# A change to a kernel

A Trainium2 kernel in raw Bass. Each change is traced through the code before it is run; then its result is given, and at the end why.

## The inputs

From the reference program:

~~~python
kernel_name = 'mk_seq_preln_d1_jaxref_r8_daf3a8'
~~~

The reference program's inputs, by name, type and shape:

~~~text
L0_attn_x: float32 [1, 2048, 256]
L0_attn_global_tokens: float32 [1, 16, 256]
L0_attn_ln_scale: float32 [256]
L0_attn_ln_bias: float32 [256]
L0_attn_Wq: float32 [256, 256]
L0_attn_Wk: float32 [256, 256]
L0_attn_Wv: float32 [256, 256]
L0_attn_Wo: float32 [256, 256]
L0_ffn_gate_w: float32 [64, 256]
L0_ffn_w_gate: float32 [64, 176, 256]
L0_ffn_w_up: float32 [64, 176, 256]
L0_ffn_w_down: float32 [64, 256, 176]
L0_ffn_sh_gate: float32 [352, 256]
L0_ffn_sh_up: float32 [352, 256]
L0_ffn_sh_down: float32 [256, 352]
~~~

## The kernel

This version passes the check below. Parts that the changes do not touch are left out, as marked.

~~~python
from contextlib import ExitStack
import concourse.bass as bass
from concourse import mybir
F32 = mybir.dt.float32
BF16 = mybir.dt.bfloat16
I32 = mybir.dt.int32
U32 = mybir.dt.uint32
ALU = mybir.AluOpType
ACT = mybir.ActivationFunctionType
AX = mybir.AxisListType
P = 128
T, D = 2048, 256
NT = T // P
DC = D // P
# ... lines 15 to 22 left out
EX, TOPK, F, FS = 64, 6, 176, 352
CAP = 2 * ((T * TOPK + EX - 1) // EX)
MAIN = 256
TPE = CAP // P
FT = F - P
W1C = 2 * P + 64 + FT
META = D
ROW = 272
ZW = 2176
ZN = EX * P * ROW // (P * ZW)
LN_EPS = 1e-5
SM_SCALE = float(HD) ** -0.5
NEG = -1e30
BIG = 1 << 15
# ... lines 37 to 42 stand in the diff
NQ = NT // 4
WARM = (10, 3, 2)
PIECES = ((0, 1), (1, 3), (4, 4), (8, 4), (12, 4))
NORMED = (0, 1, NQ, 2 * NQ)
BY_DVE = range(2, 6)
FSP = FC * P
class Step:
    def __init__(self, off, i=None, coef=0):
        self.off, self.i, self.coef = off, i, coef
    def __add__(self, n):
        return Step(self.off + n, self.i, self.coef)
    def __sub__(self, n):
        return self + -n
    def times(self, per, n=0):
        const = per * self.off + n
        return const if self.i is None else self.i * (per * self.coef) + const
    def turn(self, per, n=0, ring=UN):
        const = per * (self.off // ring) + n
        return const if self.i is None else self.i * (per * self.coef // ring) + const
# ... lines 62 to 67 stand in the diff
    def first(self, n=1):
        return self.i is None and self.off < n
def build(nc, x, glob, ln_s, ln_b, wq, wk, wv, wo, gate, w1, w2, shg, shu, shd, out):
    rows = nc.dram_tensor("expert_rows", (EX * CAP, ROW), F32, kind="Internal").ap()
    acc_a = nc.dram_tensor("acc_a", (T, D), F32, kind="Internal").ap()
    acc_b = nc.dram_tensor("acc_b", (T, D), F32, kind="Internal").ap()
    with ExitStack() as ctx:
        def sb(name, shape, dt=F32):
            return ctx.enter_context(nc.sbuf_tensor(name, shape, dt))
        def sem(name):
            return ctx.enter_context(nc.semaphore(name))
        def sem2(name, n=2):
            return [sem(f"{name}{j}") for j in range(n)]
        PS = ctx.enter_context(nc.psum_tensor("PS", [P, 8, 512], F32))
# ... lines 82 to 91 left out
        iota_e = sb("iota_e", [P, EX])
# ... lines 93 to 95 left out
        wq_s, wk_s, wv_s, wo_s = (sb(n, [P, DC, D]) for n in ("wq_s", "wk_s", "wv_s", "wo_s"))
        gate_s = sb("gate_s", [P, DC, EX])
        shg_s = sb("shg_s", [P, DC, FSP])
        shu_s = sb("shu_s", [P, DC, FSP])
        shd_s = sb("shd_s", [P, 3, D])
        XN = sb("XN", [P, 2, D])
# ... lines 102 to 121 left out
        SMX = sb("SMX", [P, NT * D])
        SM = SMX[:, 0:2 * H * NK].rearrange("p (t h k) -> p t h k", t=2, h=H)
        XA = SMX[:, :].rearrange("p (t d) -> p t d", t=NT)
# ... lines 125 to 127 left out
        AO = sb("AO", [P, 2, D])
        AOT = sb("AOT", [P, 2, DC, P])
        X1 = sb("X1", [P, NT, D])
# ... lines 131 to 133 left out
        gexp = sb("gexp", [P, EX])
# ... lines 135 to 141 left out
        hot = sb("hot", [P, 2, TOPK, EX], BF16)
        half = sb("half", [P, TOPK // 2, EX], BF16)
        hotp = sb("hotp", [P, TOPK, EX])
        M = sb("M", [P, 2, EX], BF16)
        Macc = sb("Macc", [P, EX], BF16)
# ... lines 147 to 149 left out
        slot = sb("slot", [P, UN, TOPK], I32)
        cmaxf = sb("cmaxf", [P, 1])
        cmax = sb("cmax", [P, 1], I32)
        TH = sb("TH", [P, FC, P])
        SG1 = sb("SG1", [P, FC, P])
        SH = sb("SH", [P, FC, P])
        TH2 = sb("TH2", [P, FC, 2 * P])
        SG2 = sb("SG2", [P, FC, 2 * P])
        SH2 = sb("SH2", [P, FC, 2 * P])
        W1 = sb("W1", [P, UN, DC, W1C])
        W2 = sb("W2", [P, UN, 2, D])
# ... lines 161 to 169 stand in the diff
        zero = sb("zero", [P, ZW])
        XB = sb("XB", [P, NT, D])
        gkv_loaded, wq_loaded = sem("gkv_loaded"), sem("wq_loaded")
        ln_loaded, wog_loaded = sem("ln_loaded"), sem("wog_loaded")
        ident_ready, mask_ready = sem("ident_ready"), sem("mask_ready")
        sh_loaded = sem("sh_loaded")
        init_done = sem("init_done")
        dconst = sem("dconst")
        zero_ready, tile_zeroed = sem("zero_ready"), sem2("tile_zeroed", TPE)
        glob_done, glob_evac, glob_values = sem("glob_done"), sem("glob_evac"), sem("glob_values")
        x_loaded = sem2("x_loaded", len(PIECES))
# ... lines 181 to 188 left out
        vw_loaded = sem2("vw_loaded", UN)
# ... lines 190 to 201 left out
        slot_ready, slot_stored = sem("slot_ready"), sem2("slot_stored", UN)
        cnt_done, cmax_ready = sem("cnt_done"), sem("cmax_ready")
# ... lines 204 to 208 left out
        sh_mul, shd_done, sh_add = sem("sh_mul"), sem("shd_done"), sem("sh_add")
        a_ready, b_ready = sem("a_ready"), sem("b_ready")
        ew_loaded = sem2("ew_loaded", UN)
        idx_ready = sem("idx_ready")
        xg_loaded = sem2("xg_loaded", UN)
        dve_e = sem("dve_e")
        et_done, et_evac = sem("et_done"), sem("et_evac")
        gu_done, gt_done = sem("gu_done"), sem("gt_done")
        silu_ready, h_ready = sem("silu_ready"), sem("h_ready")
        dn_done, y_ready = sem("dn_done"), sem("y_ready")
        y_stored = sem2("y_stored", UN)
# ... lines 220 to 227 stand in the diff
        PT_ps = PS[0:NK, 0:4, :].rearrange("p g (j q) -> p g j q", j=NJ)
        AOT_ps = PS[:, 4, 0:D].rearrange("p (c q) -> p c q", c=DC)
        XT_ps = PS[:, 4, D:2 * D].rearrange("p (c q) -> p c q", c=DC)
        O_ps = PS[:, 4, 0:H * HV].rearrange("p (h v) -> p h v", h=H)
        X2T_ps = PS[:, 5, 0:D].rearrange("p (c q) -> p c q", c=DC)
        gate_ps = PS[:, 5, D:D + EX]
        pos_ps = PS[:, 5, D + EX:D + 2 * EX]
        cnt_ps = PS[:, 5, D + 2 * EX:D + 3 * EX]
        down_ps = PS[:, 6, 0:D]
        V_ps = PS[:, 6, 0:D]
        WO_ps = PS[:, 6, D:2 * D]
        last_pos_ps = PS[:, 6, 0:EX]
        u_ps = PS[:, 6, 0:FSP].rearrange("p (f t) -> p f t", f=FC)
        Q_ps = PS[:, 7, 0:D].rearrange("p (c q) -> p c q", c=DC)
        K_ps = PS[:, 7, D:2 * D].rearrange("p (c q) -> p c q", c=DC)
        g_ps = PS[:, 7, 0:FSP].rearrange("p (f t) -> p f t", f=FC)
        LB, LP, LC, LD, LE, LF = 1, 2, 3, 4, 5, 6
        def steps(step):
            for j in range(max(LP + NT + NPAIR + 1, NT + LF)):
                step(j)
        def normed(b):
            return sum(first <= b for first in NORMED)
# ... lines 250 to 253 left out
        def pair_halves():
            yield 0, slice(0, 2)
            yield 1, slice(2, FC)
        def pair_ps(first, h):
            n = (2 - h) * 2 * P
            return PS[:, first + h, 0:n].rearrange("p (f t) -> p f t", t=2 * P)
        def pair_home(p):
            return (SG2, 6) if p in (NPAIR - 1, NPAIR + 1) else (SH2, 7)
# ... lines 262 to 281 stand in the diff
        def zero_piece(engine, t, k):
            dst = rows.rearrange("(e t p) r -> t e (p r)", t=TPE, p=P)[t].rearrange("e (h w) -> e h w", h=2)
            return engine.dma_start(dst[:, :, k * ZW:(k + 1) * ZW], zero[:, :])
        @block.sync
        def _(sp):
            def piece(q):
                t, n = PIECES[q]
                sp.dma_start(X1[:, t:t + n, :], x[t * P:(t + n) * P, :].rearrange("(t p) d -> p t d", p=P))\
                  .then_inc(x_loaded[q], 16)
            piece(0)
            sp.dma_start(lns[:, 0, :], ln_s).then_inc(ln_loaded, 16)
            sp.dma_start(lns[:, 1, :], ln_b).then_inc(ln_loaded, 16)
# ... lines 294 to 296 left out
            for dst, src in ((wo_s, wo), (gate_s, gate)):
                sp.dma_start(dst[:, :, :], src.rearrange(chunk, p=P)).then_inc(wog_loaded, 16)
            sp.dma_start(shg_s[:, :, 0:FS], shg.rearrange(chunk, p=P)).then_inc(sh_loaded, 16)
            sp.dma_start(shu_s[:, :, 0:FS], shu.rearrange(chunk, p=P)).then_inc(sh_loaded, 16)
            sp.dma_start(shd_s[:, 0:2, :], shd[0:2 * P, :].rearrange(chunk, p=P)).then_inc(sh_loaded, 16)
            sp.dma_start(shd_s[0:FS - 2 * P, 2, :], shd[2 * P:FS, :]).then_inc(sh_loaded, 16)
            def weights(e, j):
                sp.dma_start(W1[:, j], w1[bass.ds(e, 1)].rearrange("e p c n -> p (e c) n")).then_inc(ew_loaded[j], 16)
                sp.dma_start(W2[:, j, 0, :], w2[bass.ds(e, 1), 0:P].rearrange("e p n -> p (e n)")).then_inc(ew_loaded[j], 16)
                for t in range(2):
                    sp.dma_start(W2[64 * t:64 * t + FT, j, 1, :], w2[bass.ds(e, 1), P:F].rearrange("e p n -> p (e n)"))\
                      .then_inc(ew_loaded[j], 16)
            slots = rows.rearrange("(e s) r -> e s r", e=EX)
            def expert_rows(e, j, first, nt):
                sp.dma_start(XG[:, j, 0:nt, :], slots[bass.ds(e, 1), first * P:(first + nt) * P, :].rearrange("e (p t) r -> p (e t) r", t=nt))\
                  .then_inc(xg_loaded[j], 16)
            def step(s):
                a = s
                if live(a):
                    sp.wait_ge(v_evac, a + 1)
                    if a >= UN:
                        sp.wait_ge(pv_done, RG * (a - UN + 1))
                    v = a % UN
                    sp.dma_start(VW[WIN:WK, v, 0], VS[0:BLK, a % UN]).then_inc(vw_loaded[v], 16)
                    sp.dma_start(VW[0:WK, v, 1], VS[BLK - WIN:P, a % UN]).then_inc(vw_loaded[v], 16)
                    if a > 0:
                        sp.dma_start(VW[0:WIN, v, 0], VS[P - WIN:P, (a - 1) % UN]).then_inc(vw_loaded[v], 16)
                if s == LF + 2:
                    for j in range(UN):
                        weights(j, j)
            steps(step)
            n0 = MAIN // P
            sp.wait_ge(routed, 1)
            for j in range(UN):
                expert_rows(j, j, 0, n0)
            sp.wait_ge(cmax_ready, 1)
            most = sp.value_load(cmax[0:1, 0:1], min_val=0, max_val=T)
            with sp.Fori(0, EX // UN - 1) as i:
                for j in range(UN):
                    hold(sp, et_done, i * UN + (j + 1))
                    hold(sp, idx_ready, i * UN + (j + 1))
                    expert_rows(i * UN + (j + UN), j, 0, n0)
                    hold(sp, dn_done, i * UN + (j + 1))
                    weights(i * UN + (j + UN), j)
            with sp.If(most > MAIN):
                with sp.Fori(0, EX // UN) as i:
                    for j in range(UN):
                        hold(sp, idx_ready, i * UN + (EX - UN + j + 1))
                        hold(sp, dn_done, i * UN + (EX - UN + j + 1))
                        expert_rows(i * UN + j, j, n0, TPE - n0)
                        weights(i * UN + j, j)
                sp.wait_ge(ew_loaded[0], 64)
            with sp.Else():
                sp.wait_ge(ew_loaded[0], 64)
            def tokens(v, q):
                n = T // 4
                return v[q * n:(q + 1) * n, :].rearrange("(t p) d -> p t d", p=P)
            sp.wait_ge(b_closed, 1)
# ... lines 355 to 361 stand in the diff
        def _(pe):
            def warm(n):
                for _ in range(n):
                    pe.matmul(PS[0:WK, 5, 0:P], ident[:, 0:WK], ident[:, :], start=True, stop=True)
            pe.wait_ge(ident_ready, 1)
            warm(WARM[0])
            def global_keys():
                pe.wait_ge(gkv_loaded, 16 * 3)
                for c in range(DC):
                    for d in range(DC):
                        mm = pe.matmul(PS[:, 0, c * G:(c + 1) * G], wk_s[:, d, c * P:(c + 1) * P], gT[:, d, :],
                                       start=(d == 0), stop=(d == DC - 1))
                mm.then_inc(glob_done, 1)
            def global_values():
                for d in range(DC):
                    mm = pe.matmul(PS[WK:NK, 5, 0:D], gT[:, d, :], wv_s[:, d, :], start=(d == 0), stop=(d == DC - 1),
# ... lines 378 to 393 left out
            def step(s):
                a, b1, b2, c, d1, d2, e1, e2 = (s - k for k in (0, LB, LP, LC, LD, LE, LE, LF))
                if live(b1):
# ... lines 397 to 403 left out
                    for half in range(2):
                        for k in range(DC):
                            for w in range(NB):
                                for g in (2 * half, 2 * half + 1):
                                    r = slice(32 * g, 32 * g + 32)
# ... lines 409 to 422 left out
                if live(a):
# ... lines 424 to 438 left out
                    elif a < LP:
# ... lines 440 to 475 left out
                if live(a) or live(c):
# ... lines 477 to 480 left out
                    if early(e2):
                        pe.wait_ge(sh_add, e2 + 1)
# ... lines 483 to 514 left out
                if early(e1):
                    pe.wait_ge(v_evac, min(a + 1, NT))
                    pe.wait_ge(x1_ready, min(c + 1, NT))
                    if early(e2):
                        pe.wait_ge(sh_add, e2 + 1)
# ... lines 520 to 565 left out
            def pair_down(p):
# ... lines 567 to 569 left out
                else:
                    pe.wait_ge(sh_add, NL + 2 * min(p, NPAIR))
# ... lines 572 to 631 left out
            first, second = ([v] for v in pair_halves())
# ... lines 633 to 646 left out
            pair_up(0, first)
# ... lines 648 to 652 left out
            pair_up(1, first)
# ... lines 654 to 668 left out
                pair_up(p, pair_halves())
                if p < NPAIR - 1:
                    pair_down(p - 1)
            pe.wait_ge(cmax_ready, 1)
            most = pe.value_load(cmax[0:1, 0:1], min_val=0, max_val=T)
            def experts(base, nt):
# ... lines 675 to 685 stand in the diff
                    j, q = e.slot, e.odd
                    pe.wait_ge(ew_loaded[j], e.turn(64, 64 + base * 64 // UN))
                    pe.wait_ge(et_evac, e.times(1, base + 1))
                    if base or not e.first(2):
                        pe.wait_ge(h_ready, e.times(2, 2 * base - 2))
                    for u in range(2):
                        for d in range(DC):
# ... lines 693 to 738 stand in the diff
            pair_down(NPAIR)
            pair_up(NPAIR + 1, pair_halves())
            pair_down(NPAIR + 1)
        @block.scalar
        def _(act):
            chunk = "(c p) n -> p c n"
            for dst, src in ((gT, glob), (wk_s, wk), (wv_s, wv)):
# ... lines 746 to 750 left out
            def normalise(a):
# ... lines 752 to 755 left out
                act.activation(XN[:, a % 2, :], X1[:, a, :], ACT.Identity,
                               bias=shift1[:, a:a + 1], scale=scale1[:, a:a + 1]).then_inc(xn_ready, 1)
            normalise(0)
            def globals_in():
                act.wait_ge(glob_done, 1)
                gk = PS[:, 0, 0:DC * G].rearrange("p (c g) -> p c g", c=DC)
# ... lines 762 to 771 left out
            def pt_copies(b, first):
                for n in (first, first + 1):
# ... lines 774 to 777 left out
            def queries_keys(a):
# ... lines 779 to 781 left out
                for e in range(2):
                    act.mul(QT[:, a % 2, :, :, e, :], Q_ps.rearrange("p c (k q) -> p c k q", k=NB), parity[:, e:e + 1])
# ... lines 784 to 790 left out
            def step(s):
                a, b1, b2, c, d1, d2, e1 = (s - k for k in (0, LB, LP, LC, LD, LE, LE))
                if s == LF + 1:
                    na = T // P * D // 4
# ... lines 795 to 861 left out
            for s in range(NT + 1):
                step(s)
# ... lines 864 to 898 left out
            act.wait_ge(cmax_ready, 1)
            most = act.value_load(cmax[0:1, 0:1], min_val=0, max_val=T)
            def experts(base, nt):
                n = nt * P
                def silus(e):
                    q = e.odd
                    act.wait_ge(gu_done, e.times(1, base + 1))
                    if base or not e.first(2):
# ... lines 907 to 926 stand in the diff
                experts(EX, TPE - MAIN // P)
                act.wait_ge(cmax_ready, 1)
            with act.Else():
                act.wait_ge(cmax_ready, 1)
            for p in range(NPAIR, NPAIR + NTP):
                for h, fs in pair_halves():
# ... lines 933 to 935 left out
                    elif p > 0:
                        act.wait_ge(sg2_ready, 2 * (p - 1) + h + 1)
                    act.activation(TH2[:, fs, :], pair_ps(0, h), ACT.Silu).then_inc(th2_ready, 1)
        @block.vector
        def _(dve):
# ... lines 941 to 945 left out
            dve.tensor_reduce(parity[:, :], ident[:, :].rearrange("p (b e d) -> p e b d", e=2, d=HD), AX.XY, ALU.add)\
               .then_inc(dconst, 2)
            class Chain:
                def __init__(self, sem, s, per, base=0):
                    self.sem, self.s, self.per, self.n, self.base = sem, s, per, 0, base
                def __call__(self, ins, held=False):
                    self.n += 1
                    ins.then_inc(self.sem, 1)
                    value = self.s.times(self.per, self.base + self.n)
# ... lines 955 to 960 left out
            def moments(q):
                first, n = PIECES[q]
                dve.wait_ge(x_loaded[q], 16)
                for t in range(first, first + n):
                    dve.bn_stats(stats[:, t, :], X1[:, t, :]).then_inc(stat1, 1)
                for t in range(first, first + n):
# ... lines 967 to 971 left out
            def global_values():
                dve.wait_ge(glob_done, 2)
                for t in range(UN):
                    for k in range(NB):
                        i = dve.tensor_copy(VW[WK:NK, t, k, :, 0:HD], PS[WK:NK, 5, 0:D].rearrange("p (h v) -> p h v", h=H))
# ... lines 977 to 987 left out
            def link(ins):
                linked[0] += 1
                ins.then_inc(dve_l, 1)
                dve.wait_ge(dve_l, linked[0])
# ... lines 992 to 994 left out
            def residual(c):
                dve.wait_ge(vo_done, c + LC + 1)
                if c in (0, NQ):
                    dve.wait_ge(res_ready, c // NQ + 1)
                x1 = X1[:, c, :]
                signal(dve.scalar_tensor_tensor(out=x1, in0=x1, scalar=res_scale[:, c:c + 1], in1=WO_ps,
                                                op0=ALU.mult, op1=ALU.add), x1_ready, c + 1)
                link(dve.bn_stats(stats3[:, :], x1))
                if c > 0:
                    dve.wait_ge(x2_ready, c)
                link(dve.bn_aggr(mv3[:, :], stats3[:, :]))
                dve.tensor_scalar(veps[:, :], mv3[:, 1:2], LN_EPS, None, ALU.add).then_inc(var_ready, 1)
            def weights(d2):
                wts = XR[:, d2 % UN, META + TOPK:META + 2 * TOPK]
                dve.wait_ge(gexp_ready, d2 + 1)
                link(dve.scalar_tensor_tensor(out=wsum[:, :], in0=gsum[:, :], scalar=1e-20, in1=esum[:, :],
                                              op0=ALU.mult, op1=ALU.add))
                link(dve.reciprocal(winv[:, :], wsum[:, :]))
                dve.tensor_scalar(wts, etop[:, :], winv[:, 0:1], None, ALU.mult).then_inc(wts_ready, 1)
# ... lines 1014 to 1017 left out
            def choice(d1):
                dve.wait_ge(gate_done, d1 + 1)
                if d1 > 0:
                    dve.wait_ge(gexp_ready, d1)
                link(dve.max(top[:, :], gate_ps))
                dve.tensor_scalar(gmax[:, :], top[:, 0:1], -1.0, None, ALU.mult).then_inc(gmax_ready, 1)
                signal(dve.max_index(topi[:, :], top[:, :], gate_ps), topi_ready, d1 + 1)
# ... lines 1025 to 1043 left out
            def rows(c):
# ... lines 1045 to 1048 left out
                dve.tensor_scalar(XR[:, c % UN, 0:D], X1[:, c, :], mv3[:, 0:1], rstd3[:, 0:1],
                                  ALU.subtract, ALU.mult).then_inc(x2_ready, 1)
            def attended(b2):
# ... lines 1052 to 1055 left out
                dve.tensor_tensor(AO[:, b2 % 2, :].rearrange("p (h v) -> p h v", h=H), O_ps[:, :, 0:HD],
                                  rden[:, :].unsqueeze(2).broadcast_to([P, H, HD]), ALU.mult).then_inc(ao_ready, 1)
            def step(s):
                b1, b2, c, d1, d2, e1, e2 = (s - k for k in (LB, LP, LC, LD, LE, LE, LF))
                if live(b1):
# ... lines 1061 to 1065 left out
                    for g in range(RG):
# ... lines 1067 to 1073 left out
                        dve.scalar_tensor_tensor(out=sm, in0=sp_, scalar=SM_SCALE,
                                                 in1=mk,
                                                 op0=ALU.mult, op1=ALU.add).then_inc(s_read, 1)
                if early(e2):
                    dve.wait_ge(shd_done, e2 + 1)
                    dve.scalar_tensor_tensor(out=X1[:, e2, :], in0=down_ps, scalar=res_shift[:, e2:e2 + 1], in1=X1[:, e2, :],
                                             op0=ALU.add, op1=ALU.add).then_inc(sh_add, 1)
# ... lines 1081 to 1088 left out
                if live(b1) and b1 + 2 in BY_DVE:
# ... lines 1090 to 1092 left out
                    dve.tensor_scalar(XN[:, n % 2, :], X1[:, n, :], scale1[:, n:n + 1], shift1[:, n:n + 1],
                                      ALU.mult, ALU.add).then_inc(xn_by_dve, 1)
# ... lines 1095 to 1102 left out
                if early(e1):
# ... lines 1104 to 1106 left out
                    dve.scalar_tensor_tensor(out=SG1[:, :, :], in0=TH[:, :, :], scalar=1.0, in1=g_ps,
                                             op0=ALU.add, op1=ALU.mult).then_inc(sg_ready, 1)
# ... lines 1109 to 1121 left out
                if early(e1):
# ... lines 1123 to 1126 left out
                    dve.scalar_tensor_tensor(out=SH[:, :, :], in0=SG1[:, :, :], scalar=0.5, in1=u_ps,
                                             op0=ALU.mult, op1=ALU.mult).then_inc(sh_mul, 1)
                if live(b2):
                    attended(b2)
            def pair_add(p):
                dve.wait_ge(d2_done, p + 1)
                for t in range(2):
                    b = NL + 2 * p + t
                    dve.scalar_tensor_tensor(out=X1[:, b, :], in0=PS[:, pair_home(p)[1], t * D:(t + 1) * D],
                                             scalar=res_shift[:, b:b + 1], in1=X1[:, b, :],
                                             op0=ALU.add, op1=ALU.add).then_inc(sh_add, 1)
            def pair_product(p):
                for h, fs in pair_halves():
# ... lines 1140 to 1142 left out
                    dve.scalar_tensor_tensor(out=SG2[:, fs, :], in0=TH2[:, fs, :], scalar=1.0, in1=pair_ps(0, h),
                                             op0=ALU.add, op1=ALU.mult).then_inc(sg2_ready, 1)
            def pair_hidden(p):
                for h, fs in pair_halves():
# ... lines 1147 to 1150 left out
                    dve.scalar_tensor_tensor(out=pair_home(p)[0][:, fs, :], in0=SG2[:, fs, :], scalar=0.5, in1=pair_ps(2, h),
                                             op0=ALU.mult, op1=ALU.mult).then_inc(sh2_ready, 1)
            for s in range(NT + 1):
                step(s)
# ... lines 1155 to 1159 left out
            choice(B - 2)
# ... lines 1161 to 1168 left out
            choice(B - 1)
# ... lines 1170 to 1177 left out
            choice(B)
# ... lines 1179 to 1186 left out
            for p in range(3, NPAIR):
                if p == NPAIR - 1:
                    dve.wait_ge(cnt_done, 1)
                    link(dve.tensor_reduce(cmaxf[:, :], cnt_ps, AX.X, ALU.max))
                    dve.tensor_copy(cmax[:, :], cmaxf[:, :]).then_inc(cmax_ready, 1)
# ... lines 1192 to 1194 left out
                    pair_add(p - 1)
            dve.wait_ge(cmax_ready, 1)
            most = dve.value_load(cmax[0:1, 0:1], min_val=0, max_val=T)
            def experts(base, nt):
                n = nt * P
                def choices(e):
# ... lines 1201 to 1216 stand in the diff
                    dve.wait_ge(et_done, e.times(1, base + 1))
# ... lines 1218 to 1224 stand in the diff
                    if base or not e.first(2):
                        dve.wait_ge(dn_done, e.times(1, base - 1))
                    dve.tensor_tensor(HE[:, q, 0, 0:n], SL[:, q, 0, 0:n], PS[:, 2 + q, MAIN:MAIN + n], ALU.mult)\
                       .then_inc(h_ready, 1)
                def tail_products(e):
                    q = e.odd
                    dve.wait_ge(silu_ready, e.times(2, 2 * base + 2))
# ... lines 1232 to 1255 stand in the diff
                experts(EX, TPE - MAIN // P)
                dve.wait_ge(cmax_ready, 1)
            with dve.Else():
                dve.wait_ge(cmax_ready, 1)
# ... lines 1260 to 1273 stand in the diff
                    dve.wait_ge(th2_ready, 2 * p + h + 1)
                    dve.wait_ge(u2_done, 2 * p + h + 1)
                    dve.tensor_tensor(hid[:, fs, :], TH2[:, fs, :], pair_ps(2, h), ALU.mult).then_inc(sh2_ready, 1)
            dve.wait_ge(d2_done, NPAIR)
            tail_product(NPAIR)
# ... lines 1279 to 1289 stand in the diff
            count = [0]
            def link(ins):
                count[0] += 1
                ins.then_inc(cst, 1)
                pool.wait_ge(cst, count[0])
            pool.memset(power[:, :], -0.5)
            link(pool.memset(ident[:, :], 0.0))
            pool.affine_select(out=ident[:, :], in_=ident[:, :], compare_op=ALU.not_equal, fill=1.0, base=0,
                               pattern=[[-1, P]], channel_multiplier=1).then_inc(ident_ready, 1)
            pool.iota(iota_e[:, :], pattern=[[1, EX]], base=0, channel_multiplier=0, allow_small_or_imprecise_dtypes=True)
            pool.iota(token1[:, :], pattern=[[1, NT]], base=1, channel_multiplier=NT,
                      allow_small_or_imprecise_dtypes=True).then_inc(init_done, 1)
            def norms(first, n):
                r = slice(first, first + n)
                mean, var, p = mv1[:, r, 0], mv1[:, r, 1], power[:, 0:n]
                pool.wait_ge(var1_ready, first + n)
                link(pool.tensor_scalar(vt1[:, r], var, 1.0 + LN_EPS, LN_EPS * LN_EPS, ALU.mult, ALU.add))
                pool.tensor_scalar(neg1[:, r], mean, -1.0, None, ALU.mult)
                link(pool.tensor_tensor(scale1[:, r], vt1[:, r], p, ALU.pow))
                pool.tensor_tensor(shift1[:, r], neg1[:, r], scale1[:, r], ALU.mult).then_inc(norm_ready, 1)
            def residual_norms(first, n):
                r = slice(first, first + n)
                var, p = mv1[:, r, 1], power[:, 0:n]
                link(pool.tensor_scalar(rt2[:, r], var, LN_EPS, None, ALU.add))
                link(pool.tensor_tensor(rt1[:, r], rt2[:, r], p, ALU.pow))
                pool.tensor_tensor(res_shift[:, r], neg1[:, r], rt1[:, r], ALU.mult)
                pool.tensor_scalar(res_scale[:, r], rt1[:, r], 1.0, None, ALU.add).then_inc(res_ready, 1)
            norms(0, 1)
            pool.memset(tri[:, :], 1.0)
            link(pool.memset(mask[:, :, :], 0.0))
            for e in range(2):
                mk = mask[e * BLK:(e + 1) * BLK, :, 0:WK]
                link(pool.affine_select(out=mk, in_=mk, compare_op=ALU.is_gt, fill=NEG, base=0,
                                        pattern=[[0, NB], [1, WK]], channel_multiplier=-1))
                link(pool.affine_select(out=mk, in_=mk, compare_op=ALU.is_ge, fill=NEG, base=WIN,
                                        pattern=[[0, NB], [-1, WK]], channel_multiplier=1))
            pool.memset(mask[:, 0, 0:WIN], NEG).then_inc(mask_ready, 1)
            norms(1, NQ - 1)
            link(pool.affine_select(out=tri[:, :], in_=tri[:, :], compare_op=ALU.is_gt, fill=0.0, base=0,
# ... lines 1329 to 1334 left out
            norms(NQ, NQ)
            norms(2 * NQ, 2 * NQ)
            residual_norms(0, NQ)
            residual_norms(NQ, NT - NQ)
            for k in range(ZN):
                zero_piece(pool, 1, k).then_inc(tile_zeroed[1], 16)
            def step(s):
                c, d1, d2 = s - LC, s - LD, s - LE
                def root(c):
                    pool.wait_ge(var_ready, c + 1)
                    if c > 0:
                        pool.wait_ge(x2_ready, c)
                    pool.tensor_tensor(rstd3[:, :], veps[:, :], power[:, 0:1], ALU.pow).then_inc(rstd_ready, 1)
                if live(c) and c < NT - 1:
                    root(c)
                if c * 2 in range(ZN):
                    for k in (2 * c, 2 * c + 1):
                        zero_piece(pool, 2, k).then_inc(tile_zeroed[2], 16)
                if live(d1):
                    if d1 >= UN:
                        pool.wait_ge(slot_stored[d1 % UN], 96 * (d1 // UN))
                    pool.tensor_copy(XR[:, d1 % UN, META + 2 * TOPK:META + 2 * TOPK + 1], token1[:, d1:d1 + 1])\
                        .then_inc(token_ready, 1)
                if live(d2):
                    pool.wait_ge(pos_done, d2 + 1)
                    pool.wait_ge(m_ready, d2 + 1)
                    if d2 > 0:
                        pool.wait_ge(macc_ready, d2)
                    pool.tensor_tensor(Macc[:, :], Macc[:, :], M[:, d2 % 2, :], ALU.add).then_inc(macc_ready, 1)
                    if d2 < TPE:
                        pool.wait_ge(tile_zeroed[d2], 16 * ZN)
                    pool.wait_ge(slot_ready, d2 + 1)
                    pool.wait_ge(wts_ready, d2 + 1)
                    pool.wait_ge(token_ready, d2 + 1)
                    for k in range(TOPK):
                        if c == NT - 1 and k == TOPK // 2:
                            root(c)
                        pool.indirect_dma_start(rows, bass.IndirectOffsetOnAxis(ap=slot[:, d2 % UN, k:k + 1], axis=0),
                                                XR[:, d2 % UN, :], None, bounds_check=EX * CAP - 1,
                                                oob_is_err=False).then_inc(slot_stored[d2 % UN], 16)
            steps(step)
            for t in range(UN):
                pool.wait_ge(slot_stored[t], 96 * NT // UN)
            pool.sem_inc(routed, 1)
            pool.wait_ge(cmax_ready, 1)
            most = pool.value_load(cmax[0:1, 0:1], min_val=0, max_val=T)
# ... lines 1381 to 1387 stand in the diff
                hold(pool, idx_ready, e.times(1, 1))
                if not e.first(2):
                    before = e - 2
                    hold(pool, y_stored[before.slot], before.turn(16 * n0, 16 * n0))
                added(e, acc_b if e.odd else acc_a, n0, 0)
            def rest(e):
                hold(pool, idx_ready, e.times(1, EX + 1))
                if not e.first():
                    before = e - 1
                    hold(pool, y_stored[before.slot], before.turn(16 * n1, 16 * n1 + 16 * n0 * EX // UN))
                added(e, acc_a, n1, EX)
            n0 = MAIN // P
            n1 = TPE - n0
# ... lines 1401 to 1403 left out
            def close_a(nt):
                for j in (0, 2):
                    pool.wait_ge(y_stored[j], 16 * nt * EX // UN)
            def close_b(nt):
                for j in (1, 3):
                    pool.wait_ge(y_stored[j], 16 * nt * EX // UN)
                pool.sem_inc(b_closed, 1)
            def add_a2():
                x1, xa = (v[:, 2 * NQ:3 * NQ, :] for v in (X1, XA))
# ... lines 1413 to 1426 stand in the diff
            with pool.If(most > MAIN):
                for j in range(UN):
                    pool.wait_ge(y_stored[j], 16 * n0 * EX // UN)
                in_flight(pool, rest)
                close_a(n0 + n1)
# ... lines 1432 to 1446 stand in the diff
    from concourse import mybir as _mybir
    from concourse.bass_utils import run_bass_kernel_spmd as _run
    a = {k: _np.asarray(v) for k, v in inputs.items()}
    wg = a["L0_ffn_w_gate"].transpose(0, 2, 1)
    wu = a["L0_ffn_w_up"].transpose(0, 2, 1)
    w1 = _np.zeros((EX, D, W1C), wg.dtype)
    w1[:, :, 0:P] = wg[:, :, 0:P]
    w1[:, :, P:2 * P] = wu[:, :, 0:P]
    w1[:, :, 2 * P:2 * P + FT] = wg[:, :, P:F]
    w1[:, :, 2 * P + 64:W1C] = wu[:, :, P:F]
    data = [
        ("x", a["L0_attn_x"].reshape(T, D)), ("glob", a["L0_attn_global_tokens"].reshape(G, D).T),
# ... lines 1459 to 1461 left out
        ("w1", w1.reshape(EX, DC, P, W1C).transpose(0, 2, 1, 3)),
# ... lines 1463 to 1471 left out
    args.append(nc.dram_tensor("out", (T, D), F32, kind="ExternalOutput").ap())
    build(nc, *args)
    r = _run(nc, [arrays], core_ids=[0])
    return r.results[0]["out"].reshape(1, T, D)
~~~

## The check

Each version is built for the chip and then run in the instruction-level simulator with its race detector on. The run must end, and the outputs must be finite and agree with the reference within bounds. A version can fail by a data race, a semaphore race, a deadlock, NaN or inf, wrong values, a read of memory that it has not written, or a refusal by the build. The simulator fills memory that was never written with NaN and refuses most reads of bytes that still belong to an earlier tile.

## Change 1, to the kernel above

~~~diff
--- before.py
+++ after.py
@@ -37,6 +37,7 @@
 UN = 4
 FC = 3
 NL = 2
+UX = 8
 NTL = 4
 NPAIR = (NT - NL - NTL) // 2
 NTP = NTL // 2
@@ -62,6 +63,9 @@
     @property
     def slot(self):
         return self.off % UN
+    @property
+    def choice(self):
+        return self.off % UX
     @property
     def odd(self):
         return self.off % 2
@@ -161,9 +165,9 @@
         XG = sb("XG", [P, UN, 2, ROW])
         XET = sb("XET", [P, 2, DC, MAIN])
         hit = sb("hit", [P, 2, TOPK])
-        wsel = sb("wsel", [P, UN, 2])
+        wsel = sb("wsel", [P, UX, 2])
         lost = sb("lost", [P, 2])
-        dest = sb("dest", [P, UN, 2], I32)
+        dest = sb("dest", [P, UX, 2], I32)
         SL = sb("SL", [P, 2, 2, MAIN])
         HE = sb("HE", [P, 2, 2, MAIN])
         YE = sb("YE", [P, UN, 2, D])
@@ -220,8 +224,7 @@
         b_closed = sem("b_closed")
         a_in, b_in = sem2("a_in", 4), sem2("b_in", 4)
         a2_added = sem("a2_added")
-        a_added, out_stored = sem("a_added"), sem("out_stored")
-        sum_ready = sem2("sum_ready", 4)
+        a_added, sum_ready, out_stored = sem("a_added"), sem("sum_ready"), sem("out_stored")
         cst = sem("cst")
         S_ps = PS[:, 0:4, 0:NJ * NK].rearrange("p g (j k) -> p g j k", j=NJ)
         SM_v = SM[:, :, :, :].rearrange("p t (g j) k -> p t g j k", g=RG)
@@ -262,20 +265,20 @@
         def vw_all(b):
             return 48 * (b // UN + 1) - (16 if b % UN == 0 else 0)
         def in_flight(engine, step):
-            for j in range(UN):
+            for j in range(UX):
                 step(Step(j))
-            with engine.Fori(0, EX // UN - 2) as i:
-                for j in range(UN):
-                    step(Step(UN + j, i, UN))
-            for j in range(UN):
-                step(Step(EX - UN + j))
+            with engine.Fori(0, EX // UX - 2) as i:
+                for j in range(UX):
+                    step(Step(UX + j, i, UX))
+            for j in range(UX):
+                step(Step(EX - UX + j))
         def has(e):
             return e.i is not None or 0 <= e.off < EX
         def quarter(v, q):
             return v[0:T, :].rearrange("(p t) d -> p t d", p=P)[:, q * NQ:(q + 1) * NQ, :]
         def held(v, q):
             return v[:, q * NQ:(q + 1) * NQ, :]
-        TAIL = (4, 7)
+        TAIL, DOWN = 4, ((1, 5), (6, 7))
         NE = 3
         ctx.enter_context(nc.allow_low_precision(reason="whole numbers up to 16"))
         block = ctx.enter_context(nc.Block())
@@ -355,7 +358,7 @@
             for q in range(4):
                 sp.dma_start(held(XB, q), quarter(acc_b, q)).then_inc(b_in[q], 16)
             for q in range(4):
-                sp.wait_ge(sum_ready[q], 1)
+                sp.wait_ge(sum_ready, q + 1)
                 sp.dma_start(tokens(out, q), held(X1, q)).then_inc(out_stored, 16)
             sp.wait_ge(out_stored, 16 * 4)
         @block.tensor
@@ -675,11 +678,11 @@
                 n = nt * P
                 def rows_t(e):
                     pe.wait_ge(xg_loaded[e.slot], e.turn(16, 16 + base * 16 // UN))
-                    if base or not e.first(2):
-                        pe.wait_ge(et_evac, e.times(1, base - 1))
+                    if base or not e.first():
+                        pe.wait_ge(et_evac, e.times(1, base))
                     for t in range(nt):
                         for d in range(DC):
-                            mm = pe.transpose(PS[:, e.odd, d * MAIN + t * P:d * MAIN + (t + 1) * P],
+                            mm = pe.transpose(PS[:, 0, d * MAIN + t * P:d * MAIN + (t + 1) * P],
                                               XG[:, e.slot, t, d * P:(d + 1) * P], ident[:, :])
                     mm.then_inc(et_done, 1)
                 def hidden(e):
@@ -693,46 +696,53 @@
                             mm = pe.matmul(PS[:, 2 + q, u * MAIN:u * MAIN + n], W1[:, j, d, u * P:(u + 1) * P],
                                            XET[:, q, d, 0:n], start=(d == 0), stop=(d == DC - 1))
                     mm.then_inc(gu_done, 1)
+                    if base or not e.first():
+                        pe.wait_ge(h_ready, e.times(2, 2 * base))
                     for d in range(DC):
-                        mm = pe.matmul(PS[0:W1C - 2 * P, TAIL[q], 0:n], W1[:, j, d, 2 * P:W1C], XET[:, q, d, 0:n],
+                        mm = pe.matmul(PS[0:W1C - 2 * P, TAIL, 0:n], W1[:, j, d, 2 * P:W1C], XET[:, q, d, 0:n],
                                        start=(d == 0), stop=(d == DC - 1))
                     mm.then_inc(gt_done, 1)
-                def down(e):
+                def down_main(e):
+                    j, q = e.slot, e.odd
+                    pe.wait_ge(h_ready, e.times(2, 2 * base + 1))
+                    if not base and e.first(2):
+                        pe.wait_ge(sh_add, NT - NTL)
+                    else:
+                        pe.wait_ge(y_ready, e.times(nt, base * (MAIN // P) - nt))
+                    for t in range(nt):
+                        pe.matmul(PS[:, DOWN[q][t], 0:D], HE[:, q, 0, t * P:(t + 1) * P], W2[:, j, 0, :],
+                                  start=True, stop=False)
+                def down_tail(e):
                     j, q = e.slot, e.odd
                     pe.wait_ge(h_ready, e.times(2, 2 * base + 2))
-                    if base or not e.first():
-                        pe.wait_ge(y_ready, e.times(nt, base * (MAIN // P)))
-                    c = slice(q * D, (q + 1) * D)
-                    for t in range(nt):
-                        pe.matmul(PS[:, 5 + t, c], HE[:, q, 0, t * P:(t + 1) * P], W2[:, j, 0, :], start=True, stop=False)
                     for t in range(nt):
                         r = slice(64 * t, 64 * t + FT)
-                        mm = pe.matmul(PS[:, 5 + t, c], HE[r, q, 1, t * P:(t + 1) * P], W2[r, j, 1, :],
+                        mm = pe.matmul(PS[:, DOWN[q][t], 0:D], HE[r, q, 1, t * P:(t + 1) * P], W2[r, j, 1, :],
                                        start=False, stop=True)
                     mm.then_inc(dn_done, 1)
                 def step(e):
-                    if has(e + 1):
-                        hidden(e + 1)
+                    hidden(e)
                     if has(e + 2):
                         rows_t(e + 2)
-                    down(e)
+                    if e.odd:
+                        down_main(e - 1)
+                        down_main(e)
+                        down_tail(e - 1)
+                        down_tail(e)
                 if not base:
                     pair_down(NPAIR - 2)
                     pe.wait_ge(sg2_ready, 2 * NPAIR)
                 rows_t(Step(0))
-                rows_t(Step(1))
                 if not base:
                     pair_down(NPAIR - 1)
-                hidden(Step(0))
-                if not base:
-                    pe.wait_ge(sh_add, NT - NTL)
+                rows_t(Step(1))
                 in_flight(pe, step)
             experts(0, MAIN // P)
             with pe.If(most > MAIN):
                 experts(EX, TPE - MAIN // P)
-                pe.wait_ge(cmax_ready, 1)
+                pe.wait_ge(y_ready, TPE * EX)
             with pe.Else():
-                pe.wait_ge(cmax_ready, 1)
+                pe.wait_ge(y_ready, MAIN // P * EX)
             pair_gate(NPAIR)
             pair_up(NPAIR, pair_halves())
             pair_gate(NPAIR + 1)
@@ -907,20 +917,20 @@
                         act.wait_ge(h_ready, e.times(2, 2 * base - 2))
                     act.activation(SL[:, q, 0, 0:n], PS[:, 2 + q, 0:n], ACT.Silu).then_inc(silu_ready, 1)
                     act.wait_ge(gt_done, e.times(1, base + 1))
-                    act.activation(SL[0:FT, q, 1, 0:n], PS[0:FT, TAIL[q], 0:n], ACT.Silu).then_inc(silu_ready, 1)
+                    act.activation(SL[0:FT, q, 1, 0:n], PS[0:FT, TAIL, 0:n], ACT.Silu).then_inc(silu_ready, 1)
                 def weighted(e):
                     act.wait_ge(dn_done, e.times(1, base + 1))
                     act.wait_ge(idx_ready, e.times(1, base + 1))
                     if base or not e.first(UN):
                         act.wait_ge(y_stored[e.slot], e.turn(16 * nt, base // UN * 32))
                     for t in range(nt):
-                        act.mul(YE[:, e.slot, t, :], PS[:, 5 + t, e.odd * D:(e.odd + 1) * D],
-                                wsel[:, e.slot, t:t + 1]).then_inc(y_ready, 1)
+                        act.mul(YE[:, e.slot, t, :], PS[:, DOWN[e.odd][t], 0:D],
+                                wsel[:, e.choice, t:t + 1]).then_inc(y_ready, 1)
                 def step(e):
-                    if has(e + 1):
-                        silus(e + 1)
-                    weighted(e)
-                silus(Step(0))
+                    silus(e)
+                    if e.odd:
+                        weighted(e - 1)
+                        weighted(e)
                 in_flight(act, step)
             experts(0, MAIN // P)
             with act.If(most > MAIN):
@@ -1201,16 +1211,18 @@
                     j = e.slot
                     link = Chain(dve_e, e, NE, base * NE)
                     dve.wait_ge(xg_loaded[j], e.turn(16, 16 + base // UN * 16))
-                    if base or not e.first(UN):
-                        dve.wait_ge(y_stored[j], e.turn(16 * nt, base // UN * 32))
+                    if not e.first(UX):
+                        dve.wait_ge(y_stored[j], e.turn(16 * nt, base // UN * 32 - 16 * nt))
+                    elif base:
+                        dve.wait_ge(y_stored[j], base // UN * 32)
                     idx, wts = (XG[:, j, 0:nt, META + k * TOPK:META + (k + 1) * TOPK] for k in range(2))
                     token = XG[:, j, 0:nt, META + 2 * TOPK]
                     hh = hit[:, 0:nt, :]
                     link(dve.scalar_tensor_tensor(out=hh, in0=idx, scalar=iota_e[:, bass.ds(e.times(1), 1)], in1=wts,
                                                   op0=ALU.is_equal, op1=ALU.mult))
-                    link(dve.tensor_reduce(wsel[:, j, 0:nt], hh, AX.X, ALU.add))
+                    link(dve.tensor_reduce(wsel[:, e.choice, 0:nt], hh, AX.X, ALU.add))
                     link(dve.tensor_scalar(lost[:, 0:nt], token, 0.0, float(BIG), ALU.is_equal, ALU.mult))
-                    dve.scalar_tensor_tensor(out=dest[:, j, 0:nt], in0=lost[:, 0:nt], scalar=-1.0, in1=token,
+                    dve.scalar_tensor_tensor(out=dest[:, e.choice, 0:nt], in0=lost[:, 0:nt], scalar=-1.0, in1=token,
                                              op0=ALU.add, op1=ALU.add).then_inc(idx_ready, 1)
                     link.end()
                 def rows_t(e):
@@ -1218,7 +1230,7 @@
                     if base or not e.first(2):
                         dve.wait_ge(gt_done, e.times(1, base - 1))
                     dve.tensor_copy(XET[:, e.odd, :, 0:n],
-                                    PS[:, e.odd, :].rearrange("p (c n) -> p c n", c=DC)[:, :, 0:n]).then_inc(et_evac, 1)
+                                    PS[:, 0, :].rearrange("p (c n) -> p c n", c=DC)[:, :, 0:n]).then_inc(et_evac, 1)
                 def product(e):
                     q = e.odd
                     dve.wait_ge(silu_ready, e.times(2, 2 * base + 1))
@@ -1232,24 +1244,22 @@
                     for t in range(nt):
                         c = slice(t * P, (t + 1) * P)
                         i = dve.tensor_tensor(HE[64 * t:64 * t + FT, q, 1, c], SL[0:FT, q, 1, c],
-                                              PS[64:64 + FT, TAIL[q], c], ALU.mult)
+                                              PS[64:64 + FT, TAIL, c], ALU.mult)
                     i.then_inc(h_ready, 1)
                 def step(e):
-                    if has(e + 1):
-                        product(e + 1)
+                    product(e)
                     if has(e + 2):
                         rows_t(e + 2)
-                    if has(e + 1):
-                        tail_products(e + 1)
-                        choices(e + 1)
+                    tail_products(e)
+                    if has(e + 2):
+                        choices(e + 2)
                 rows_t(Step(0))
                 rows_t(Step(1))
                 if not base:
                     pair_add(NPAIR - 2)
                     pair_add(NPAIR - 1)
                 choices(Step(0))
-                product(Step(0))
-                tail_products(Step(0))
+                choices(Step(1))
                 in_flight(dve, step)
             experts(0, MAIN // P)
             with dve.If(most > MAIN):
@@ -1260,14 +1270,16 @@
             def add_a(q):
                 x1, xa = (v[:, q * NQ:(q + 1) * NQ, :] for v in (X1, XA))
                 dve.wait_ge(a_in[q], 16)
-                dve.wait_ge(sh_add, min(NT - NTL, (q + 1) * NQ))
+                dve.wait_ge(sh_add, min(NT, (q + 1) * NQ))
                 dve.tensor_tensor(x1, x1, xa, ALU.add).then_inc(a_added, 1)
             def add_b(q):
                 x1, xb = (v[:, q * NQ:(q + 1) * NQ, :] for v in (X1, XB))
                 dve.wait_ge(b_in[q], 16)
-                dve.wait_ge(sh_add, min(NT, (q + 1) * NQ))
-                dve.wait_ge(a_added, min(q, 2) + 1)
-                dve.tensor_tensor(x1, x1, xb, ALU.add).then_inc(sum_ready[q], 1)
+                if q == 2:
+                    dve.wait_ge(a2_added, 1)
+                else:
+                    dve.wait_ge(a_added, min(q, 2) + 1)
+                dve.tensor_tensor(x1, x1, xb, ALU.add).then_inc(sum_ready, 1)
             def tail_product(p):
                 hid = pair_home(p)[0]
                 for h, fs in pair_halves():
@@ -1279,11 +1291,12 @@
             add_a(0)
             add_a(1)
             tail_product(NPAIR + 1)
-            add_a(3)
-            dve.wait_ge(a_added, 3)
             pair_add(NPAIR)
             add_b(0)
+            add_b(1)
             pair_add(NPAIR + 1)
+            add_b(2)
+            add_a(3)
             add_b(3)
         @block.gpsimd
         def _(pool):
@@ -1381,7 +1394,7 @@
             def added(e, target, nt, base):
                 for t in range(nt):
                     hold(pool, y_ready, e.times(nt, base * n0 + t + 1))
-                    pool.indirect_dma_start(target, bass.IndirectOffsetOnAxis(ap=dest[:, e.slot, t:t + 1], axis=0),
+                    pool.indirect_dma_start(target, bass.IndirectOffsetOnAxis(ap=dest[:, e.choice, t:t + 1], axis=0),
                                             YE[:, e.slot, t, :], None, bounds_check=T - 1, oob_is_err=False,
                                             compute_op=ALU.add).then_inc(y_stored[e.slot], 16)
             def main(e):
@@ -1413,14 +1426,6 @@
                 pool.wait_ge(a_in[2], 16)
                 pool.wait_ge(sh_add, 3 * NQ)
                 pool.tensor_tensor(x1, x1, xa, ALU.add).then_inc(a2_added, 1)
-            def add_b(q):
-                x1, xb = (v[:, q * NQ:(q + 1) * NQ, :] for v in (X1, XB))
-                pool.wait_ge(b_in[q], 16)
-                if q == 2:
-                    pool.wait_ge(a2_added, 1)
-                else:
-                    pool.wait_ge(a_added, q + 1)
-                pool.tensor_tensor(x1, x1, xb, ALU.add).then_inc(sum_ready[q], 1)
             def load_a():
                 for q in range(4):
                     pool.dma_start(held(XA, q), quarter(acc_a, q)).then_inc(a_in[q], 16)
@@ -1432,15 +1437,11 @@
                 load_a()
                 close_b(n0 + n1)
                 add_a2()
-                add_b(1)
-                add_b(2)
             with pool.Else():
                 close_a(n0)
                 load_a()
                 close_b(n0)
                 add_a2()
-                add_b(1)
-                add_b(2)
 def kernel(**inputs):
     import numpy as _np
     import concourse.bacc as _bacc
~~~

### Trace

1. Hunks in order.
 - `UX = 8` and `choice` (off % 8) are added.
 - `wsel` and `dest` grow from 4 to 8 slots (64 bytes per partition in all).
 - `sum_ready` becomes one semaphore.
 - `in_flight` unrolls by 8. `TAIL` becomes bank 4 alone and `DOWN = ((1, 5), (6, 7))`.
 - SP waits `sum_ready, q + 1`.
 - PE: transposes go to bank 0 only; the tail matmul waits on `h_ready`; `down` splits in two and runs in pairs; `pair_down(NPAIR - 1)` moves before `rows_t(Step(1))`; the branch ends wait on `y_ready`.
 - ACT: `silus(e)`, then two `weighted` on odd e.
 - DVE: `choices` run two ahead with a new `y_stored` wait; `rows_t` reads bank 0.
 - DVE's closing order and `add_a`/`add_b` waits change; Pool's `add_b` is removed; Pool reads `dest[e.choice]`.

2. `in_flight`: 8 head steps, `Fori(0, 6)` with off 8 to 15 and coef 8, then off 56 to 63, so 8 + 48 + 8 = 64. In the loop `e + 2` reaches off 17: slot 1, choice 1, odd 1, all invariant since coef is 8. `turn(32)` at off 16, i = 0 is 32 * 4, and each trip adds 32 * 8 // 4 = 64, which is right for two ring turns. At the end `has` stops offs 64 and 65.

3. PE start. Does the moved `pair_down(4)` deadlock? NPAIR = 5. DVE runs `rows_t(0)`, `rows_t(1)`, then `pair_add(3)`. PE runs `rows_t(0)`, `pair_down(4)`, `rows_t(1)`. The printed branch is `else: pe.wait_ge(sh_add, NL + 2 * min(p, NPAIR))`. For p = 4 that would ask for 10, which only `pair_add(3)` supplies. DVE would meanwhile sit at `et_done >= 2`, a cycle. The branch before that `else` is left out.
 What the printed code constrains: `pair_home(4)` is `(SG2, 6)`, apart from pair 3's `(SH2, 7)`, so pair 4 need not await pair 3's add. p = 0 needs no special case, because the formula yields NL. Pairs 1 to 3 share bank 7 and need the formula. `min(p, NPAIR)` only matters if p = 6 takes it. That leaves p = 4 as the natural exception. This is inference, so some risk remains, but no printed line shows the cycle.

4. `rows_t` on bank 0. PE waits `et_evac >= e` for e >= 1. DVE copies after `et_done >= e + 1` and increments `et_evac`. e = 1 needs the first copy, e = 2 the second. In the overflow pass e = 0 waits for 64. Bank 0's earlier gate data is covered by `sg2_ready >= 10`. Each transpose set spans d * 256 + t * 128, ending at column 512, one bank. XET[q] is reused after `gt_done >= e - 1`, which is hidden(e - 2). Closed.

5. `hidden`. Main halves wait `h_ready >= 2e - 2`, so both products of e - 2 have read bank 2 + q. The tail waits `h_ready >= 2e`, so tail product e - 1 has read bank 4. ACT's tail silu of e - 1 precedes that product through `silu_ready`, so ACT and DVE do not meet in bank 4 either. SL[q] is protected by ACT's `h_ready >= 2e - 2`.

6. First trips for deadlock. PE: hidden(0), rows_t(2) with `et_evac >= 2`, hidden(1) main, wait `h_ready >= 2`. DVE step 0: product(0), rows_t(2) on `et_done >= 3` (already issued before hidden(1)), tail product 0 giving 2, choices(2). PE finishes hidden(1), rows_t(3). DVE: product(1), rows_t(3), tail product 1 giving 4. PE: down_main(0) needs 1, down_main(1) needs 3, down_tail(0) 2, down_tail(1) 4. ACT: silus(0), silus(1), weighted(0), weighted(1). Then hidden(2), and product(2) needs `dn_done >= 1`, already given. No cycle. At e = 63, rows_t and choices are skipped and the last four down calls have all their operands.

7. DOWN banks. Banks 1 and 5 serve even e, 6 and 7 odd e. `y_ready >= nt * (e - 1)` means experts through e - 2 have been weighted: e = 2 needs 2, e = 3 needs 4. In overflow nt = 1 (TPE = 384 // 128 = 3): e = 0 waits 127, covering expert 62's 126; e = 1 waits 128. ACT may read banks 1 and 5 while PE's down_tail(e) writes 6 and 7, different banks, so the PSUM page of the Trainium skill (collision per bank and quadrant) is met.
 Each open accumulation group has its own bank, so a `start=True` for the odd expert clears no bit of the even one. The two tail row tiles write different banks. For the first two experts, `sh_add >= 12` covers pair adds in 6 and 7; bank 1 was covered by `sg2_ready`; bank 5's count read precedes those adds on DVE.

8. SP feeding. `expert_rows(e + 4)` needs `et_done` and `idx_ready` e + 1 and, through the earlier trip, `dn_done >= e`. choices(e) now runs at DVE step e - 2. choices(5) at step 3 needs SP past `dn_done >= 1`, supplied in PE step 1. rows_t(e + 4) for odd e runs in PE step e + 2, before that step's downs, and needs only down(e - 1), done at step e. weights(e + 4) needs down(e), at latest step e + 1. No cycle.

9. `choices`. Slots 0 to 7 first written without a wait in the main pass. choices(8), off 8, waits `y_stored[0] >= 32 * 2 - 32 = 32`, which is expert 0's two scatters, so its dest and wsel are free. In overflow e < 8 wait 512 (16 experts * 32), and e = 8 waits 16 * 2 + 512 - 16 = 528, overflow expert 0. Could a later expert of the slot complete the count early? main(e + 2) holds on e's full count before main(e + 4) is issued, so no. Chain order 0, 1, 2, ... matches `times(3, n)`. `link.end()` is untouched. ACT and Pool both use `e.choice`; YE stays on `e.slot` with its own wait.

10. Branch ends. `y_ready` totals 64 * 2 = 128 in Else, plus 64 = TPE * EX = 192 in If. Both are reached without PE. This wait is what frees bank 1 for `pair_gate(NPAIR)`. Bank 0 was evacuated before hidden(63), and banks 2, 3 before down(63). `pair_down(5)` and `(6)` need `sh_add >= 12`, already true.

11. Closing sums. DVE order: add_a(0), add_a(1), tail_product(6), pair_add(5), add_b(0), add_b(1), pair_add(6), add_b(2), add_a(3), add_b(3). add_a waits `sh_add` 4, 8, 16; the 16 comes from pair_add(6) before it. add_b(0) and (1) wait `a_added` 1 and 2; add_b(2) waits `a2_added`, Pool's add after `sh_add >= 12`; add_b(3) waits 3, reached by add_a(3). The `sh_add` waits dropped from add_b are inherited through those. `sum_ready` rises in order 0 to 3, matching SP's `q + 1`. With Pool's add_b gone, nobody waits on the old list.

12. Weighing. Every printed reuse of a bank or slot has a matching wait, and the trips run without a cycle. The riskiest place is the moved `pair_down(4)`, whose own wait lies partly in omitted lines; bank 6 in `pair_home` points to it not needing pair 3. The riskiest new access is the early rewriting of `dest`, closed by `dve.wait_ge(y_stored[j], e.turn(16 * nt, base // UN * 32 - 16 * nt))`. The forecast is a pass.

Verdict before the run: it passes the check (chance of passing: 80 in 100).

### Result

The version passed the check.

## Why change 1 passed

A near version failed with a data race:

~~~text
PsumBankConflict: PSUM bank conflict (core 0): PE WRITE(PS) and the earlier Activation READ(PS) both use PSUM bank 1, partitions 0-31, and nothing orders them: the earlier instruction is Activation instruction #800 and engine PE is only synchronized with Activation instructions through #799.
Prior Instruction I-5181 : ACT Activation wait:S[y_stored2]>=480 out=[dt.float32@YE_set+1024:[[2048, 128], [1, 256]]] in=[dt.float32@PS_set+512:[[4096, 128], [1, 256]], 0, dt.float32@wsel_set+12:[[16, 128], [1, 1]], 0] func=ActivationFunctionType.Identity  update:S[y_ready]++1
[cut]
~~~

From that version to this one:

~~~diff
--- before.py
+++ after.py
@@ -741,7 +741,7 @@
             with pe.If(most > MAIN):
                 experts(EX, TPE - MAIN // P)
-                pe.wait_ge(cmax_ready, 1)
+                pe.wait_ge(y_ready, TPE * EX)
             with pe.Else():
-                pe.wait_ge(cmax_ready, 1)
+                pe.wait_ge(y_ready, MAIN // P * EX)
             pair_gate(NPAIR)
             pair_up(NPAIR, pair_halves())
~~~

It could most easily have broken after the last expert. The change moves the down results into `DOWN = ((1, 5), (6, 7))`, so bank 1 now holds an even expert's result that ACT reads in `weighted`. After the branch the late pairs use banks 0 and 1 again: ACT reads them as `pair_ps(0, h)`, so `pair_gate(NPAIR)` likely is the conflicting writer (its body is left out).

`pe.wait_ge(y_ready, MAIN // P * EX)` asks for 2 * 64 = 128, so both reads of all 64 experts are over; the other branch asks for 3 * 64 = 192.

The near version waited on `cmax_ready`, already met before the experts ran. PE's last wait on `y_ready` was in `down_main` of expert 63, at 2 * 62 = 124, which covers experts 0 to 61. The message fits: `YE_set+1024` is slot 2, `wsel_set+12` is choice 6, and `S[y_stored2]>=480` is 32 * 15, so the read is expert 62, t = 0.

The rule comes from the message and the PSUM page of the Trainium skill: two engines may not touch one bank and quadrant unordered. Before the change banks 0 and 1 held transposes, which DVE had evacuated before PE's last `hidden`, while ACT's reads in `weighted` lay in banks 5 and 6.

On a chip. No chip run of this version is shown, and a pass in the simulator leaves that open.

The trace in hindsight. The forecast was right. Step 10 decided it: "This wait is what frees bank 1", with 128 and 192 correctly counted. No step's conclusion proved false here, but step 5 misstates one read: of the two products of e - 2 only `product` reads bank 2 + q, while `tail_products` reads bank 4. Step 7's 2 * (e - 1) gives 124 at expert 63, which agrees with the near version's unguarded expert 62. Step 3 rested on a left-out branch of `pair_down` and inferred that pair 4 takes an exception; the pass settles that no deadlock arises there in the simulator, though not by which line. Step 10's values for `pair_down(5)` and `pair_down(6)` also rested on that left-out branch. Step 12 ranked the moved `pair_down(4)` as the riskiest place and the `dest` reuse as the riskiest new access, while the near run broke at the bank 1 hand-over.

To carry over. When a change moves a loop's PSUM results into other banks, find the code after the loop that writes those banks and check that its engine waits for the last iteration's readers, not only for those two iterations back.
